# A change to a kernel

A Trainium2 kernel in raw Bass. Each change is traced through the code before it is run; then its result is given, and at the end why.

## The inputs

From the reference program:

~~~python
kernel_name = 'mk_adj_preln_d1_adj_r2_9be7b9'
_drawn_inputs = setup_inputs
def setup_inputs(seed: int=0):
    np.random.seed(seed)
    _w = jnp.asarray
    def _rec_inputs():
        import jax
        import jax.numpy as jnp
        _gk = jax.random.key(seed)
        x = -0.0002928 + 1 * jax.random.normal(jax.random.fold_in(_gk, 1), (8192, 256), jnp.float32)
        _a = jax.random.bernoulli(jax.random.fold_in(_gk, 2), 0.000244141, (8192, 8192))
        _a = jnp.logical_or(_a, jnp.swapaxes(_a, -1, -2))
        _a = jnp.logical_or(_a, jnp.eye(8192, dtype=bool))
        adj = _a.astype(jnp.int32)
        return (x, adj)
    x, adj = _rec_inputs()
    def _L0_gnn_setup():
        import jax, jax.numpy as jnp
        import numpy as np
        N = 4096
        IN_F = 256
        OUT_F = 256
        ALPHA = 0.2
        key = jax.random.key(seed)
        k1, k2, k3, k4, k5 = jax.random.split(key, 5)
        inp = jax.random.normal(k1, (N, IN_F), dtype=jnp.float32)
        adj = jax.random.randint(k2, (N, N), 0, 2, dtype=jnp.int32)
        W1 = jax.random.normal(k3, (IN_F, OUT_F), dtype=jnp.float32) * (1.0 / np.sqrt(IN_F))
        b1 = jnp.zeros((OUT_F,), dtype=jnp.float32)
        a = jax.random.normal(k4, (2 * OUT_F,), dtype=jnp.float32) * (1.0 / np.sqrt(2 * OUT_F))
        a1 = a[:OUT_F]
        a2 = a[OUT_F:]
        b2 = jnp.zeros((), dtype=jnp.float32)
        return {'inp': inp, 'adj': adj, 'W1': W1, 'b1': b1, 'a1': a1, 'a2': a2, 'b2': b2}
    _L0_gnn_all = _L0_gnn_setup()
    _L0_gnn_in = {k: v for k, v in _L0_gnn_all.items() if k in ('W1', 'b1', 'a1', 'a2', 'b2')}
    del _L0_gnn_all
    return {'x': x, 'adj': adj, 'L0_gnn_W1': _L0_gnn_in['W1'], 'L0_gnn_b1': _L0_gnn_in['b1'], 'L0_gnn_a1': _L0_gnn_in['a1'], 'L0_gnn_a2': _L0_gnn_in['a2'], 'L0_gnn_b2': _L0_gnn_in['b2']}
def setup_inputs(seed=0):
    import zlib
    import numpy as np
    out = dict(_drawn_inputs(seed))
    spreads = {'L0_gnn_b1': (0.0, 0.1)}
    factors = {'L0_gnn_a1': 2.805}
    for name, (base, spread) in spreads.items():
        noise = np.random.default_rng([zlib.crc32(name.encode()), seed]).standard_normal(out[name].shape)
        drawn = base * np.exp(spread * noise) if base else spread * noise
        out[name] = jnp.asarray(drawn.astype(out[name].dtype))
    for name, factor in factors.items():
        out[name] = (out[name] * factor).astype(out[name].dtype)
    return out
~~~

## The kernel

This version passes the check below. Parts that the changes do not touch are left out, as marked.

~~~python
import numpy as np
import concourse.bass as bass
from concourse import mybir
from contextlib import ExitStack
F32, BF16, I32, I16 = mybir.dt.float32, mybir.dt.bfloat16, mybir.dt.int32, mybir.dt.int16
ALU = mybir.AluOpType
ACT = mybir.ActivationFunctionType
AX = mybir.AxisListType.X
RMAX = bass.bass_isa.ReduceOp.max
P = 128
N, D = 8192, 256
KD = D // P
BITS = 8
PACK_ROWS = P * BITS
PACKS = N // PACK_ROWS
TILES = N // P
TPP = TILES // PACKS
STEP_COLS = N // TPP
SUB = 512
SEGS = 8
SLOTS = P // 2
PAIRS = TPP
GROUP_COLS = 2
WORD = 2 << BITS
EMPTY = (1 << BITS) - 1
LOWEST = 0.5 - EMPTY
S2, ONE = D, D + 1
S1 = D + 1
ROW = D + 1
WIDE = D + 2
ALPHA = 0.2
EPS = 1e-5
MASKED = -1000000000000.0
SPREAD = 60.0
BATCH = 2
BATCHES = TILES // BATCH
# ... lines 37 to 42 stand in the diff
    def __init__(self, eng, sem, passed, start=0):
        self.eng, self.sem, self.passed, self.n = eng, sem, passed, start
    def link(self, instruction, apart=False):
        instruction.then_inc(self.sem, 1)
        self.n = self.n + 1
        if apart:
            wait_apart(self.eng, self.sem, self.n, self.passed)
        else:
            self.eng.wait_ge(self.sem, self.n)
def wait_apart(eng, sem, value, passed):
    eng.wait_ge(sem, value)
    eng.sem_inc(passed, 1)
def gat_kernel(nc, x, adj, W1, b1, a1, a2, b2, out):
    ctx = ExitStack()
    with ctx:
        def sb(name, shape, dt=F32):
            return ctx.enter_context(nc.sbuf_tensor(name, shape, dt))
        def sem(name):
            return ctx.enter_context(nc.semaphore(name))
        table = nc.dram_tensor("table", (N, ROW), F32, kind="Internal").ap()
# ... lines 63 to 70 stand in the diff
        row_bit = sb("row_bit", [P, 2, PAIRS, BITS], I32)
        bit_mask = sb("bit_mask", [P, BITS], I32)
        top8 = sb("top8", [P, 2, SEGS, 8])
        winners = sb("winners", [P, TPP, SEGS * 8])
        slots = sb("slots", [P, SLOTS])
        slots_twice = sb("slots_twice", [P, 2, SLOTS])
# ... lines 77 to 84 stand in the diff
        x_again = sb("x_again", [P, 2, D])
        result = sb("result", [P, 2, D])
        recip = sb("recip", [P, 2])
        density = sb("density", [P, TILES])
        full = sb("full", [P, 2, PACKS])
        x_in = sb("x_in", [P, X_RING, BATCH, D])
        normed = sb("normed", [P, 2, BATCH, D])
        acts_t = sb("acts_t", [P, 2, KD, BATCH * P])
        stats = sb("stats", [P, 2, BATCH, 6])
        mean_var = sb("mean_var", [P, 2, BATCH, 2])
        std = sb("std", [P, 2, BATCH])
        rstd = sb("rstd", [P, 2, BATCH])
        w_ext = sb("w_ext", [P, KD, WIDE])
        bias_ext = sb("bias_ext", [P, WIDE])
        a_rows = sb("a_rows", [P, 2, D])
        b2_col = sb("b2_col", [P, 1])
        product = sb("product", [P, D])
        u1_rep = sb("u1_rep", [P, KD, P])
        s_cols = sb("s_cols", [P, TILES, 2])
        ident = sb("ident", [P, P])
        ident_bf = sb("ident_bf", [P, P], BF16)
        scaled = sb("scaled", [P, BITS, P], BF16)
# ... lines 107 to 110 left out
        bounds = sb("bounds", [P, 2])
        checks = sb("checks", [P, 8])
        flag_f = sb("flag_f", [P, 1])
        flag = sb("flag", [P, 1], I32)
        ps = ctx.enter_context(nc.psum_tensor("ps", [P, 8, SUB], F32))
        sums = [ps[:, 2 * q:2 * q + 2, :].rearrange("p k c -> p (k c)") for q in range(2)]
        slots_ps = ps[:, 6, 0:P]
        out_ps = [ps[:, 4 + q, 0:WIDE] for q in range(2)]
        h_ps = ps[:, 4:4 + BATCH, 0:WIDE]
        s1_ps = ps[:, 6, 0:BATCH * P]
        turned = ps[:, 7, :]
        adj_in = [sem(f"adj_in{i}") for i in range(4)]
        signs_done = sem("signs_done")
        packs_done = sem("packs_done")
        sums_read = sem("sums_read")
        winners_kept = sem("winners_kept")
        slots_ready = sem("slots_ready")
# ... lines 128 to 134 stand in the diff
        pv_done = sem("pv_done")
        recip_ready = sem("recip_ready")
        acts_done = sem("acts_done")
        x_again_in = [sem(f"x_again_in{i}") for i in range(2)]
        result_ready = sem("result_ready")
        out_stored = [sem(f"out_stored{i}") for i in range(2)]
# ... lines 141 to 146 left out
        x_in_sem = [sem(f"x_in{i}") for i in range(X_RING)]
# ... lines 148 to 157 left out
        normed_ready = sem("normed_ready")
        turned_ready = sem("turned_ready")
# ... lines 160 to 166 stand in the diff
        checks_ready = sem("checks_ready")
        checks_done = sem("checks_done")
        flag_ready = sem("flag_ready")
        passed = sem("passed")
# ... lines 171 to 188 left out
        adj_v = adj.rearrange("(b g t) (o s c) -> b o s g t c", g=P, t=BITS, s=2, c=SUB)
        x_batch = x.rearrange("(m i p) f -> m p i f", i=BATCH, p=P)
# ... lines 191 to 204 stand in the diff
        block = ctx.enter_context(nc.Block())
        def general_loads(sp):
            sp.wait_ge(g_s2, 1)
            sp.dma_start(s2_dram, product[0:TILES, 0:P]).then_inc(g_s2_stored, 16)
            sp.wait_ge(g_s2_stored, 16)
            sp.dma_start(g_s2b, s2_dram.rearrange("(o i) p -> o (i p)", o=1).broadcast_to([P, N])).then_inc(g_s2_in, 16)
            with sp.Fori(0, TILES) as i:
                wait_apart(sp, g_scores, i + 1, passed)
                wait_apart(sp, g_stored, 16 * i + 16, passed)
                sp.dma_start(g_row, adj.rearrange("(i p) n -> i p n", p=P)[i]).then_inc(g_row_in, 16)
                sp.dma_start(x_again[:, 0, :], x_tile[i]).then_inc(g_row_in, 16)
                with sp.Fori(0, TILES // JB) as jb:
                    wait_apart(sp, g_part, i * TILES + jb * JB + 1, passed)
                    sp.dma_start(g_h, table_jb[jb][:, :, 0:D]).then_inc(g_h_in, 16)
                wait_apart(sp, g_result, i + 1, passed)
                sp.dma_start(out_tile[i], result[:, 0, :]).then_inc(g_stored, 16)
            wait_apart(sp, g_stored, 16 * TILES + 16, passed)
        def general_scalar(act):
            with act.Fori(0, TILES) as i:
# ... lines 224 to 227 left out
        def general_tensor(pe):
            nc.tensor.transpose(ps[0:TILES, 0, 0:P], s_cols[:, :, 0], ident[:, :]).then_inc(g_turn, 1)
            with pe.Fori(0, TILES) as i:
                with pe.Fori(0, TILES // JB) as jb:
                    for jj in range(JB):
# ... lines 233 to 236 left out
                        pe.wait_ge(g_h_in, 16 * (i * (TILES // JB) + jb + 1))
                        nc.tensor.matmul(ps[:, 2, 0:D], g_blk_t, g_h[:, jj, :], start=True, stop=True).then_inc(g_part, 1)
        def general_vector(dve):
            dve.sem_inc(g_scores, 1)
            dve.sem_inc(g_stored, 16)
            dve.sem_inc(g_part, 1)
            dve.wait_ge(g_turn, 1)
            nc.vector.tensor_copy(product[0:TILES, 0:P], ps[0:TILES, 0, 0:P]).then_inc(g_s2, 1)
            dve.wait_ge(g_s2_in, 16)
            with dve.Fori(0, TILES) as i:
                order = Order(dve, g_order, passed, i * GENERAL_LINKS)
                dve.wait_ge(g_row_in, 32 * i + 32)
                dve.wait_ge(g_part, i * TILES + 1)
# ... lines 250 to 255 left out
                order.link(nc.vector.reduce_max(checks[:, 3:4], g_e, AX))
                order.link(nc.vector.memset(g_acc, 0.0))
                nc.vector.tensor_scalar(checks[:, 1:2], checks[:, 3:4], -1.0, None, ALU.mult).then_inc(g_scores, 1)
                wait_apart(dve, g_exps, i + 1, passed)
                order.link(nc.vector.reciprocal(checks[:, 4:5], checks[:, 2:3]), apart=True)
                with dve.Fori(0, TILES // JB) as jb:
                    for jj in range(JB):
                        u = i * TILES + jb * JB + jj
                        nc.vector.tensor_copy(g_blk, g_e[:, bass.ds((jb * JB + jj) * P, P)]).then_inc(g_block, 1)
# ... lines 265 to 267 left out
                        nc.vector.tensor_tensor(g_acc, g_acc, ps[:, 2, 0:D], ALU.add).then_inc(g_added, 1)
                        dve.wait_ge(g_added, u + 1)
                dve.wait_ge(g_stored, 16 * i + 16)
                order.link(nc.vector.tensor_scalar(relu_out[:, 0, :], g_acc, checks[:, 4:5], 0.0, ALU.mult, ALU.max))
                nc.vector.tensor_scalar(exp_out[:, 0, :], g_acc, checks[:, 4:5], 0.0, ALU.mult, ALU.min).then_inc(g_low, 1)
                dve.wait_ge(g_exp_out, i + 1)
                order.link(nc.vector.scalar_tensor_tensor(exp_out[:, 0, :], exp_out[:, 0, :], -1.0, relu_out[:, 0, :],
                                                          ALU.add, ALU.add))
                nc.vector.tensor_tensor(result[:, 0, :], exp_out[:, 0, :], x_again[:, 0, :], ALU.add).then_inc(g_result, 1)
        def is_first_pack(b):
            return isinstance(b, int) and b == 0
# ... lines 279 to 312 stand in the diff
            sp.dma_start(a_rows[:, 0, :], a1.rearrange("(o f) -> o f", o=1).broadcast_to([P, D])).then_inc(params_in, 16)
# ... lines 314 to 332 stand in the diff
                general_loads(sp)
            sp.nop()
        @block.gpsimd
        def _(pool):
            pool.memset(ident[:, :], 0.0).then_inc(ident_ready, 1)
            pool.iota(column[:, :], pattern=[[1, N]], base=0, channel_multiplier=0).then_inc(pool_consts, 1)
# ... lines 339 to 367 stand in the diff
            pool.tensor_copy(flag[:, :], flag_f[:, :]).then_inc(flag_ready, 1)
        @block.scalar
        def _(act):
            act.sem_inc(acts_done, 2)
            act.sem_inc(signs_done, 4)
            def load_x(u, ring):
# ... lines 374 to 384 stand in the diff
                act.wait_ge(h_ready, u + 1)
                nc.scalar.activation(acts_t[:, q, :, :].rearrange("p k c -> p (k c)"), turned, ACT.Relu)\
                    .then_inc(acts_t_ready, 1)
            def deviation(u, q):
# ... lines 389 to 415 stand in the diff
                act.wait_ge(result_ready, t + 1)
                act.dma_start(x_again[:, q, :], x_tile[t]).then_inc(x_again_in[q], 16)
            def exponents(t, q):
                act.wait_ge(logits_ready, t + 1)
                nc.scalar.activation(exps[:, q, :], logits[:, q, :], ACT.Exp, bias=zero_col[:, :]).then_inc(exps_ready, 1)
            def normalise(t, q):
                act.wait_ge(recip_ready, t + 1)
                nc.scalar.activation(relu_out[:, q, :], out_ps[q][:, 0:D], ACT.Relu, scale=recip[:, q:q + 1])
                nc.scalar.activation(exp_out[:, q, :], out_ps[q][:, 0:D], ACT.Exp, bias=zero_col[:, :],
                                     scale=recip[:, q:q + 1]).then_inc(acts_done, 1)
            def store(t, q):
                act.wait_ge(result_ready, t + 3)
                act.dma_start(out_tile[t], result[:, q, :]).then_inc(out_stored[q], 16)
            for u in range(X_RING):
                load_x(u, u)
            deviation(0, 0)
            all_steps(act, step, lambda b: None)
            for p in range(2):
                act.wait_ge(out_stored[p], 16 * (TILES // 2) + 16)
# ... lines 435 to 439 left out
        @block.tensor
        def _(pe):
# ... lines 442 to 448 stand in the diff
                pe.wait_ge(normed_ready, u + 1)
                pe.wait_ge(acts_t_ready, u + 1)
                for k in range(KD):
                    for i in range(BATCH):
                        last = nc.tensor.transpose(turned[:, (k * BATCH + i) * P:(k * BATCH + i + 1) * P],
                                                   normed[:, q, i, k * P:(k + 1) * P], ident[:, :])
                last.then_inc(turned_ready, 1)
            def project(u, q):
                pe.wait_ge(acts_t_ready, u + 2)
                pe.wait_ge(h_read, u + 1)
                for k in range(KD):
                    nc.tensor.matmul(s1_ps, u1_rep[:, k, :], acts_t[:, q, k, :], start=(k == 0), stop=(k == KD - 1))
                for i in range(BATCH):
                    for k in range(KD):
                        last = nc.tensor.matmul(h_ps[:, i, :], acts_t[:, q, k, i * P:(i + 1) * P], w_ext[:, k, :],
                                                start=(k == 0), stop=(k == KD - 1))
                last.then_inc(h_ready, 1)
            def add_signs(k, p):
                pe.wait_ge(sums_read, k + 1)
                for s in range(2):
                    pe.wait_ge(signs_done, 2 * k + s + 5)
                    for t in range(BITS):
                        last = nc.tensor.matmul(sums[p][:, s * SUB:(s + 1) * SUB], scaled[:, t, :], signs[:, s, t, :],
                                                start=(t == 0), stop=(t == BITS - 1))
                    last.then_inc(packs_done, 1)
            def turn_slots(b):
# ... lines 475 to 505 stand in the diff
            with pe.If(needed != 0):
                general_tensor(pe)
            pe.nop()
        @block.vector
        def _(dve):
            dve.sem_inc(h_read, 1)
            for q in range(2):
                dve.sem_inc(out_stored[q], 16)
            dve.sem_inc(sums_read, 2)
            dve.sem_inc(result_ready, 2)
            dve.sem_inc(acts_t_ready, 1)
# ... lines 517 to 519 left out
            nc.vector.memset(weights[:, :, :, :], 0.0)
            for t in range(BITS):
                nc.vector.memset(bit_mask[:, t:t + 1], 2 << t)
            dve.wait_ge(ident_ready, 2)
            for t in range(BITS):
                nc.vector.tensor_scalar(scaled[:, t, :], ident[:, :], float(1 << t), None, ALU.mult)\
                    .then_inc(scaled_ready, 1)
            dve.wait_ge(params_in, 80)
            setup = Order(dve, setup_order, passed)
            for c, a in ((S2, 1), (S1, 0)):
                for k in range(KD):
                    setup.link(nc.vector.tensor_tensor(product[:, :], w_ext[:, k, 0:D], a_rows[:, a, :], ALU.mult))
                    setup.link(nc.vector.reduce_sum(w_ext[:, k, c:c + 1], product[:, :], AX))
                setup.link(nc.vector.tensor_tensor(product[:, :], bias_ext[:, 0:D], a_rows[:, a, :], ALU.mult))
                setup.link(nc.vector.reduce_sum(bias_ext[:, c:c + 1], product[:, :], AX))
            setup.link(nc.vector.tensor_tensor(bias_ext[:, S1:S1 + 1], bias_ext[:, S1:S1 + 1], b2_col[:, :], ALU.add))
# ... lines 536 to 542 stand in the diff
                wait_apart(dve, stats_order, u + 1, passed)
# ... lines 544 to 551 stand in the diff
                dve.wait_ge(rstd_order, u + 1)
                dve.wait_ge(turned_ready, u + 1)
                for i in range(BATCH):
# ... lines 555 to 566 stand in the diff
                    nc.vector.tensor_scalar(
                        s1_half[rows, bass.ds(u * BATCH, BATCH), :].rearrange("p i (q t) -> p (i q) t", t=BITS),
# ... lines 569 to 589 stand in the diff
            def list_step(k, o, p):
                dve.wait_ge(packs_done, 2 * k + 4)
                nc.vector.scalar_tensor_tensor(key[:, p, :], sums[p], LOWEST, column[:, bass.ds(o * STEP_COLS, STEP_COLS)],
                                               ALU.is_gt, ALU.mult).then_inc(key_order, 1)
                dve.wait_ge(key_order, k + 1)
                nc.vector.scalar_tensor_tensor(key[:, p, :], key[:, p, :], float(WORD), sums[p], ALU.mult, ALU.add)\
                    .then_inc(sums_read, 1)
                wait_apart(dve, sums_read, k + 3, passed)
                by_seg = key[:, p, :].rearrange("p (c s) -> p s c", s=SEGS)
                for s in range(SEGS):
                    last = nc.vector.max(top8[:, p, s, :], by_seg[:, s, :])
                last.then_inc(top8_order, 1)
            def keep_winners(k, o, p):
                dve.wait_ge(top8_order, k + 1)
                nc.vector.tensor_copy(winners[:, bass.ds(o, 1), :].rearrange("p o c -> p (o c)"),
                                      top8[:, p, :, :].rearrange("p s c -> p (s c)")).then_inc(winners_kept, 1)
            def list_pack(b):
                order = Order(dve, pack_order, passed, b * PACK_LINKS)
                flat_w = winners[:, :, :].rearrange("p o c -> p (o c)")
                dve.wait_ge(winners_kept, TPP * b + TPP)
                order.link(nc.vector.reduce_max(full[:, 0, bass.ds(b, 1)],
                                                flat_w.rearrange("p (n e) -> p n e", e=8)[:, :, 7], AX), apart=True)
                for r in range(SLOTS // 8):
                    order.link(nc.vector.max(slots[:, 8 * r:8 * r + 8], flat_w), apart=True)
                    if r < SLOTS // 8 - 1:
                        order.link(nc.vector.match_replace(flat_w, slots[:, 8 * r:8 * r + 8], flat_w, -1e6), apart=True)
                nc.vector.tensor_copy(full[:, 1, bass.ds(b, 1)], slots[:, SLOTS - 1:SLOTS])
                nc.vector.tensor_scalar(
                    slots_twice[:, :, :], slots[:, :].rearrange("p (o c) -> p o c", o=1).broadcast_to([P, 2, SLOTS]),
                    float(EMPTY), None, ALU.add).then_inc(slots_ready, 1)
                dve.wait_ge(slots_turned, b + 1)
                for g in range(GROUP_COLS):
                    rows = slice(g * SLOTS, (g + 1) * SLOTS)
                    order.link(nc.vector.tensor_copy(words[rows, b, :],
                                                     slots_ps[rows, :].rearrange("p (n g) -> p n g", g=GROUP_COLS)[:, :, g]))
                order.link(nc.vector.tensor_scalar(words_less[:, :], words[:, b, :], -1.0, None, ALU.add))
# ... lines 626 to 642 stand in the diff
                    .broadcast_to([P, PAIRS, BITS]),
                    bit_mask[:, :].rearrange("p (o t) -> p o t", o=1).broadcast_to([P, PAIRS, BITS]),
                    ALU.bitwise_and).then_inc(bits_order, 1)
            def make_weights(t, q):
                dve.wait_ge(exps_ready, t + 1)
                dve.wait_ge(bits_order, t + 1)
                dve.wait_ge(pv_done, t + 1)
                for g in range(GROUP_COLS):
                    rows = slice(g * SLOTS, (g + 1) * SLOTS)
                    nc.vector.scalar_tensor_tensor(
                        diagonal(weights[rows, q, :, :].rearrange("p i c -> p (i c)"), g * BITS, P + GROUP_COLS * BITS),
                        row_bit[rows, q, :, :], 0.0,
                        exps[rows, q, :].rearrange("p (i t) -> p i t", t=BITS), ALU.is_gt, ALU.mult)\
                        .then_inc(weights_ready, 1)
            def invert(t, q):
                dve.wait_ge(pv_done, t + 3)
                nc.vector.tensor_copy(density[:, bass.ds(t, 1)], out_ps[q][:, ONE:ONE + 1])
                nc.vector.reciprocal(recip[:, q:q + 1], out_ps[q][:, ONE:ONE + 1]).then_inc(recip_ready, 1)
# ... lines 661 to 687 stand in the diff
                    invert(t - 1, 1 - q)
                if real(t, b):
# ... lines 690 to 696 stand in the diff
                    end_projection()
                list_pack(b)
            take_stats(0, 0, 0)
            dve.wait_ge(pool_consts, 1)
            all_steps(dve, step, pack_end)
            after = Order(dve, setup_order, passed, setup.n)
            after.link(nc.vector.reduce_max(checks[:, 2:3], full[:, :, :].rearrange("p a b -> p (a b)"), AX))
            after.link(nc.vector.tensor_scalar(checks[:, 2:3], checks[:, 2:3], LOWEST, None, ALU.is_gt))
            after.link(nc.vector.tensor_reduce(checks[:, 3:4], density[:, :], AX, ALU.min))
            after.link(nc.vector.tensor_scalar(checks[:, 3:4], checks[:, 3:4], 0.0, None, ALU.is_le))
            after.link(nc.vector.tensor_tensor(checks[:, 4:5], bounds[:, 0:1], bounds[:, 1:2], ALU.add))
            after.link(nc.vector.tensor_scalar(checks[:, 4:5], checks[:, 4:5], SPREAD, None, ALU.is_gt))
            after.link(nc.vector.tensor_tensor(checks[:, 5:6], checks[:, 2:3], checks[:, 3:4], ALU.max))
            nc.vector.tensor_tensor(checks[:, 0:1], checks[:, 5:6], checks[:, 4:5], ALU.max).then_inc(checks_ready, 1)
            dve.wait_ge(flag_ready, 1)
            needed = dve.value_load(flag[0:1, 0:1], min_val=0, max_val=1)
            with dve.If(needed != 0):
# ... lines 714 to 720 stand in the diff
    ap = flat[:, start:start + BITS].rearrange("p (o t) -> p o t", o=1)
    dims = [list(d) for d in ap.ap]
    return bass.AP(tensor=ap.tensor, offset=ap.offset, ap=[dims[0], [step, PAIRS], [1, BITS]])
_INS = ["x", "adj", "L0_gnn_W1", "L0_gnn_b1", "L0_gnn_a1", "L0_gnn_a2", "L0_gnn_b2"]
def kernel(**inputs):
# ... lines 726 to 735 left out
    out = nc.dram_tensor("out", (N, D), F32, kind="ExternalOutput").ap()
    gat_kernel(nc, *args, out)
    return _run(nc, [arrays], core_ids=[0]).results[0]["out"]
~~~

## The check

Each version is built for the chip and then run in the instruction-level simulator with its race detector on. The run must end, and the outputs must be finite and agree with the reference within bounds. A version can fail by a data race, a semaphore race, a deadlock, NaN or inf, wrong values, a read of memory that it has not written, or a refusal by the build. The simulator fills memory that was never written with NaN and refuses most reads of bytes that still belong to an earlier tile.

## Change 1, to the kernel above

~~~diff
--- before.py
+++ after.py
@@ -37,6 +37,7 @@
 BPS = BATCHES // TPP
 X_RING = 4
 STEPS = TILES
+RING = 4
 LAG = 9
 JB = 8
 class Order:
@@ -63,8 +64,8 @@
         s2_dram = nc.dram_tensor("s2_dram", (TILES, P), F32, kind="Internal").ap()
         adj_sb = sb("adj_sb", [P, 4, BITS, SUB], I32)
         signs = sb("signs", [P, 2, BITS, SUB], BF16)
-        gathered = sb("gathered", [P, 2, PAIRS, WIDE])
-        s1_max = sb("s1_max", [P, 2, TILES, SLOTS])
+        gathered = sb("gathered", [P, RING, PAIRS, WIDE])
+        s1_half = sb("s1_half", [P, TILES, SLOTS])
         column = sb("column", [P, N], I16)
         key = sb("key", [P, 2, STEP_COLS])
         weights = sb("weights", [P, 2, PAIRS, P])
@@ -77,8 +78,9 @@
         words = sb("words", [P, PACKS, SLOTS], I32)
         words_less = sb("words_less", [P, SLOTS], I32)
         index = sb("index", [P, PACKS, SLOTS], I32)
-        index_now = sb("index_now", [P, 2, PAIRS], I32)
+        index_now = sb("index_now", [P, RING, PAIRS], I32)
         logits = sb("logits", [P, 2, PAIRS * BITS])
+        bound = sb("bound", [P, 2, PAIRS * BITS])
         exps = sb("exps", [P, 2, PAIRS * BITS])
         relu_out = sb("relu_out", [P, 2, D])
         exp_out = sb("exp_out", [P, 2, D])
@@ -128,7 +130,7 @@
         slots_turned = sem("slots_turned")
         index_ready = sem("index_ready")
         index_copied = sem("index_copied")
-        rows_in = [sem(f"rows_in{i}") for i in range(2)]
+        rows_in = [sem(f"rows_in{i}") for i in range(RING)]
         logits_ready = sem("logits_ready")
         exps_ready = sem("exps_ready")
         weights_ready = sem("weights_ready")
@@ -160,7 +162,7 @@
         acts_t_ready = sem("acts_t_ready")
         h_ready = sem("h_ready")
         h_read = sem("h_read")
-        table_stored = [sem(f"table_stored{i}") for i in range(2)]
+        table_stored = [sem(f"table_stored{i}") for i in range(RING)]
         extremes_ready = sem("extremes_ready")
         bounds_ready = sem("bounds_ready")
         attend_ready = sem("attend_ready")
@@ -191,14 +193,12 @@
         table_batch = table.rearrange("(m i p) f -> m p i f", i=BATCH, p=P)
         x_tile = x.rearrange("(k p) f -> k p f", p=P)
         out_tile = out.rearrange("(k p) f -> k p f", p=P)
-        h_sb = [gathered[:, q, 0:BATCH, :] for q in range(2)]
-        s1_half = s1_max[:, 0, :, :]
-        m_half = s1_max[:, 1, :, :]
+        h_sb = [gathered[:, q, 0:BATCH, :] for q in range(RING)]
         flat = adj_sb[:, :, :, :].rearrange("p a t c -> p (a t c)")
         g_row, g_rowf = flat[:, 0:N], flat[:, 0:N].bitcast(F32)
         g_e = flat[:, N:2 * N].bitcast(F32)
-        g_s2b = s1_max[:, :, :, :].rearrange("p a t c -> p (a t c)")
-        g_h = gathered[:, :, :, :].rearrange("p a t c -> p (a t c)")[:, 0:JB * D].rearrange("p (j f) -> p j f", j=JB)
+        g_s2b = gathered[:, :, :, :].rearrange("p a t c -> p (a t c)")[:, 0:N]
+        g_h = s1_half[:, :, :].rearrange("p t c -> p (t c)")[:, 0:JB * D].rearrange("p (j f) -> p j f", j=JB)
         g_blk, g_blk_t = weights[:, 0, 0, :], weights[:, 0, 1, :]
         g_acc = weights[:, 1, 0:2, :].rearrange("p a c -> p (a c)")
         table_jb = table.rearrange("(b j p) f -> b p j f", j=JB, p=P)
@@ -279,34 +279,22 @@
         def real(tile, b):
             return not is_first_pack(b) and (not isinstance(tile, int) or 0 <= tile < TILES)
         def all_steps(eng, step, pack_end):
-            step(0, 0, 0, 0)
-            with eng.Fori(0, TPP // 2 - 1) as j:
-                step(2 * j + 1, 0, 2 * j + 1, 1)
-                step(2 * j + 2, 0, 2 * j + 2, 0)
-            step(TPP - 1, 0, TPP - 1, 1)
-            pack_end(0)
-            for o in range(4):
-                step(TPP + o, 1, o, o % 2)
-            with eng.Fori(2, TPP // 2) as j:
-                for p in range(2):
-                    step(2 * j + p + TPP, 1, 2 * j + p, p)
-            pack_end(1)
+            def body(k, b, o):
+                for i in range(RING):
+                    step(k + i, b, o + i, i)
+            for b in range(2):
+                for g in range(TPP // RING):
+                    body(b * TPP + g * RING, b, g * RING)
+                pack_end(b)
             with eng.Fori(2, PACKS) as b:
-                for p in range(2):
-                    step(b * TPP + p, b, p, p)
-                with eng.Fori(1, TPP // 2) as j:
-                    for p in range(2):
-                        step(b * TPP + 2 * j + p, b, 2 * j + p, p)
+                with eng.Fori(0, TPP // RING) as g:
+                    body(b * TPP + g * RING, b, g * RING)
                 pack_end(b)
-            for p in range(2):
-                step(STEPS + p, None, p, p)
-            with eng.Fori(1, TPP // 2) as j:
-                for p in range(2):
-                    step(2 * j + p + STEPS, None, 2 * j + p, p)
-            for o in range(4):
-                step(STEPS + TPP + o, None, TPP + o, o % 2)
-        def pair_value(t, q, per_use, uses=1):
-            return (t - q) * (per_use // 2) + uses * per_use
+            with eng.Fori(0, TPP // RING) as g:
+                body(g * RING + STEPS, None, 0)
+            body(STEPS + TPP, None, 0)
+        def ring_value(t, i, per_use, ring=RING, uses=1):
+            return (t - i) * (per_use // ring) + uses * per_use
         @block.sync
         def _(sp):
             sp.dma_start(w_ext[:, :, 0:D], W1.rearrange("(k p) f -> p k f", p=P)).then_inc(params_in, 16)
@@ -314,19 +302,13 @@
             sp.dma_start(a_rows[:, 1, :], a2.rearrange("(o f) -> o f", o=1).broadcast_to([P, D])).then_inc(params_in, 16)
             sp.dma_start(bias_ext[:, 0:D], b1.rearrange("(o f) -> o f", o=1).broadcast_to([P, D])).then_inc(params_in, 16)
             sp.dma_start(b2_col[:, :], b2.broadcast_to([P, 1])).then_inc(params_in, 16)
-            def step(k, b, o, p):
-                if b is None:
-                    return
-                for s in range(2):
-                    i = 2 * p + s
-                    wait_apart(sp, signs_done, 2 * k + s + 1, passed)
-                    sp.dma_start(adj_sb[:, i, :, :], adj_v[b, o, s]).then_inc(adj_in[i], 16)
-            def step_loops():
-                with sp.Fori(0, PACKS) as b:
-                    with sp.Fori(0, TPP // 2) as j:
-                        for p in range(2):
-                            step(b * TPP + 2 * j + p, b, 2 * j + p, p)
-            step_loops()
+            with sp.Fori(0, PACKS) as b:
+                with sp.Fori(0, TPP // 2) as j:
+                    for p in range(2):
+                        for s in range(2):
+                            i = 2 * p + s
+                            wait_apart(sp, signs_done, b * 16 + 4 * j + i + 1, passed)
+                            sp.dma_start(adj_sb[:, i, :, :], adj_v[b, 2 * j + p, s]).then_inc(adj_in[i], 16)
             sp.wait_ge(flag_ready, 1)
             needed = sp.value_load(flag[0:1, 0:1], min_val=0, max_val=1)
             with sp.If(needed != 0):
@@ -339,29 +321,29 @@
             pool.wait_ge(ident_ready, 1)
             pool.affine_select(out=ident[:, :], in_=ident[:, :], compare_op=ALU.not_equal, fill=1.0, base=0,
                                pattern=[[-1, P]], channel_multiplier=1).then_inc(ident_ready, 1)
-            with pool.Fori(0, BATCHES // 2) as m:
-                for q in range(2):
-                    wait_apart(pool, h_read, 2 * m + q + 2, passed)
-                    pool.dma_start(table_batch[2 * m + q], h_sb[q][:, :, 0:ROW]).then_inc(table_stored[q], 16)
+            with pool.Fori(0, BATCHES // RING) as m:
+                for q in range(RING):
+                    wait_apart(pool, h_read, RING * m + q + 2, passed)
+                    pool.dma_start(table_batch[RING * m + q], h_sb[q][:, :, 0:ROW]).then_inc(table_stored[q], 16)
             pool.wait_ge(extremes_ready, 1)
             pool.partition_all_reduce(bounds[:, :], extremes[:, :], P, RMAX).then_inc(bounds_ready, 1)
-            for q in range(2):
-                pool.wait_ge(table_stored[q], 16 * (BATCHES // 2))
+            for q in range(RING):
+                pool.wait_ge(table_stored[q], 16 * (BATCHES // RING))
             pool.wait_ge(attend_ready, 1)
             with pool.Fori(0, PACKS) as b:
                 wait_apart(pool, index_ready, b + 1, passed)
-                with pool.Fori(0, TPP // 2) as j:
-                    for p in range(2):
-                        k = b * TPP + 2 * j + p
-                        pool.wait_ge(pv_done, k + 1)
-                        pool.tensor_copy(index_now[:, p, :], index[:, b, bass.ds((2 * j + p) * PAIRS, PAIRS)])\
+                with pool.Fori(0, TPP // RING) as g:
+                    for i in range(RING):
+                        t = b * TPP + g * RING + i
+                        pool.wait_ge(pv_done, t + 1)
+                        pool.tensor_copy(index_now[:, i, :], index[:, b, bass.ds((g * RING + i) * PAIRS, PAIRS)])\
                             .then_inc(index_copied, 1)
-                        wait_apart(pool, index_copied, k + 1, passed)
+                        wait_apart(pool, index_copied, t + 1, passed)
                         for q in range(PAIRS):
                             pool.indirect_dma_start(
-                                out=gathered[:, p, q, 0:ROW], out_offset=None, in_=table,
-                                in_offset=bass.IndirectOffsetOnAxis(ap=index_now[:, p, q:q + 1], axis=0),
-                                bounds_check=N - 1, oob_is_err=False).then_inc(rows_in[p], 16)
+                                out=gathered[:, i, q, 0:ROW], out_offset=None, in_=table,
+                                in_offset=bass.IndirectOffsetOnAxis(ap=index_now[:, i, q:q + 1], axis=0),
+                                bounds_check=N - 1, oob_is_err=False).then_inc(rows_in[i], 16)
             pool.wait_ge(checks_ready, 1)
             pool.partition_all_reduce(flag_f[:, :], checks[:, 0:1], P, RMAX).then_inc(checks_done, 1)
             pool.wait_ge(checks_done, 1)
@@ -374,11 +356,11 @@
                 act.dma_start(x_in[:, ring, :, :], x_batch[u]).then_inc(x_in_sem[ring], 16)
             def take_signs(k, p, s):
                 i = 2 * p + s
-                act.wait_ge(adj_in[i], pair_value(k, p, 16))
+                act.wait_ge(adj_in[i], ring_value(k, p, 16, 2))
                 act.wait_ge(packs_done, 2 * k + s + 1)
                 nc.scalar.activation(signs[:, s, :, :], adj_sb[:, i, :, :], ACT.Sign,
                                      bias=below[:, :]).then_inc(signs_done, 1)
-            def slot(u, q, ring, last):
+            def slot(u, q, last):
                 if not last:
                     deviation(u + 1, 1 - q)
                 act.wait_ge(turned_ready, u + 3)
@@ -389,27 +371,26 @@
                 act.wait_ge(var_ready, u + 1)
                 nc.scalar.activation(std[:, q, :], mean_var[:, q, :, 1], ACT.Sqrt, bias=eps_col[:, :])\
                     .then_inc(std_ready, 1)
-            def step(k, b, o, p):
-                t = k - (LAG + 1)
-                if real(t, b):
-                    act_exps = (t, (p + LAG + 1) % 2)
+            def step(k, b, o, i):
+                p = i % 2
                 if b is not None:
                     take_signs(k, p, 0)
+                t, q = k - (LAG + 1), (i - (LAG + 1)) % 2
                 if real(t, b):
-                    exponents(*act_exps)
+                    exponents(t, q)
                 if b is not None:
                     take_signs(k, p, 1)
                 if is_first_pack(b):
-                    for i in range(BPS):
-                        last = isinstance(k, int) and BPS * k + i == BATCHES - 1
-                        slot(k * BPS + i, i % 2, i, last)
-                        if not (isinstance(k, int) and BPS * k + i + X_RING >= BATCHES):
-                            load_x(k * BPS + i + X_RING, i)
-                t, q = k - (LAG + 2), (p + LAG + 2) % 2
+                    for n in range(BPS):
+                        u = k * BPS + n
+                        slot(u, n % 2, u == BATCHES - 1)
+                        if u + X_RING < BATCHES:
+                            load_x(u + X_RING, n)
+                t, q = k - (LAG + 2), (i - (LAG + 2)) % 2
                 if real(t, b):
                     fetch_x(t, q)
                     normalise(t, q)
-                t, q = k - (LAG + 3), (p + LAG + 3) % 2
+                t, q = k - (LAG + 3), (i - (LAG + 3)) % 2
                 if real(t, b):
                     store(t, q)
             def fetch_x(t, q):
@@ -442,7 +423,7 @@
             pe.sem_inc(turned_ready, 2)
             pe.sem_inc(h_ready, 2)
             pe.sem_inc(packs_done, 2)
-            pe.sem_inc(pv_done, 2)
+            pe.sem_inc(pv_done, RING)
             pe.wait_ge(ident_ready, 2)
             pe.wait_ge(scaled_ready, BITS)
             def turn(u, q):
@@ -475,31 +456,30 @@
                 pe.wait_ge(slots_ready, b + 1)
                 nc.tensor.transpose(slots_ps, slots_twice[:, :, :].rearrange("p a c -> p (a c)"), ident[:, :])\
                     .then_inc(slots_turned, 1)
-            def weigh(t, q):
+            def weigh(t, q, ring):
                 pe.wait_ge(weights_ready, 2 * t + 2)
                 pe.wait_ge(acts_done, t + 1)
                 for i in range(PAIRS):
-                    last = nc.tensor.matmul(out_ps[q], weights[:, q, i, :], gathered[:, q, i, :],
+                    last = nc.tensor.matmul(out_ps[q], weights[:, q, i, :], gathered[:, ring, i, :],
                                             start=(i == 0), stop=(i == PAIRS - 1))
                 last.then_inc(pv_done, 1)
-            def step(k, b, o, p):
+            def step(k, b, o, i):
                 if b is not None:
-                    add_signs(k, p)
-                if isinstance(o, int) and o == 0 and not is_first_pack(b):
-                    turn_slots(PACKS - 1 if b is None else b - 1)
+                    add_signs(k, i % 2)
                 if is_first_pack(b):
-                    for i in range(BPS):
-                        u = k * BPS + i
-                        turn(u, i % 2)
-                        if not (isinstance(u, int) and u == 0):
-                            project(u - 1, 1 - i % 2)
-                t, q = k - (LAG + 1), (p + LAG + 1) % 2
+                    for n in range(BPS):
+                        u = k * BPS + n
+                        turn(u, n % 2)
+                        if u > 0:
+                            project(u - 1, 1 - n % 2)
+                t = k - (LAG + 1)
                 if real(t, b):
-                    weigh(t, q)
+                    weigh(t, (i - (LAG + 1)) % 2, (i - (LAG + 1)) % RING)
             def pack_end(b):
                 if is_first_pack(b):
                     project(BATCHES - 1, (BATCHES - 1) % 2)
                     pe.wait_ge(h_read, BATCHES + 1)
+                turn_slots(b)
             all_steps(pe, step, pack_end)
             pe.wait_ge(flag_ready, 1)
             needed = pe.value_load(flag[0:1, 0:1], min_val=0, max_val=1)
@@ -536,7 +516,7 @@
             for k in range(KD):
                 setup.link(nc.vector.tensor_copy(u1_rep[:, k, :], w_ext[:, k, S1:S1 + 1].broadcast_to([P, P])))
             def take_stats(u, q, ring):
-                dve.wait_ge(x_in_sem[ring], ring_value(u, ring))
+                dve.wait_ge(x_in_sem[ring], ring_value(u, ring, 16))
                 for i in range(BATCH):
                     last = nc.vector.bn_stats(stats[:, q, i, :], x_in[:, ring, i, :])
                 last.then_inc(stats_order, 1)
@@ -544,8 +524,6 @@
                 for i in range(BATCH):
                     last = nc.vector.bn_aggr(mean_var[:, q, i, :], stats[:, q, i, :])
                 last.then_inc(var_ready, 1)
-            def ring_value(u, ring):
-                return (u - ring) * (16 // X_RING) + 16
             def norm(u, q, ring):
                 dve.wait_ge(std_ready, u + 1)
                 nc.vector.reciprocal(rstd[:, q, :], std[:, q, :]).then_inc(rstd_order, 1)
@@ -555,12 +533,12 @@
                     last = nc.vector.tensor_scalar(normed[:, q, i, :], x_in[:, ring, i, :], mean_var[:, q, i, 0:1],
                                                    rstd[:, q, i:i + 1], ALU.subtract, ALU.mult)
                 last.then_inc(normed_ready, 1)
-            def take_rows(u, q):
+            def take_rows(u, ring):
                 dve.wait_ge(h_ready, u + 3)
-                if not (isinstance(u, int) and u < 2):
-                    dve.wait_ge(table_stored[q], pair_value(u, q, 16, uses=0))
+                if u >= RING:
+                    dve.wait_ge(table_stored[ring], ring_value(u, ring, 16, uses=0))
                 nc.vector.tensor_tensor(
-                    h_sb[q], h_ps, bias_ext[:, :].rearrange("p (o f) -> p o f", o=1).broadcast_to([P, BATCH, WIDE]),
+                    h_sb[ring], h_ps, bias_ext[:, :].rearrange("p (o f) -> p o f", o=1).broadcast_to([P, BATCH, WIDE]),
                     ALU.add).then_inc(rows_order, 1)
                 for g in range(GROUP_COLS):
                     rows = slice(g * SLOTS, (g + 1) * SLOTS)
@@ -569,21 +547,17 @@
                         s1_ps[rows, :].rearrange("p (n g t) -> p n g t", g=GROUP_COLS, t=BITS)[:, :, g, :],
                         bias_ext[rows, S1:S1 + 1], None, ALU.add)
                 dve.wait_ge(rows_order, u + 1)
-                nc.vector.tensor_copy(s_cols[:, bass.ds(u * BATCH, BATCH), :], h_sb[q][:, :, S2:S2 + 2]).then_inc(h_read, 1)
+                nc.vector.tensor_copy(s_cols[:, bass.ds(u * BATCH, BATCH), :], h_sb[ring][:, :, S2:S2 + 2]).then_inc(h_read, 1)
             def end_projection():
-                take_rows(BATCHES - 2, 0)
-                take_rows(BATCHES - 1, 1)
+                take_rows(BATCHES - 2, (BATCHES - 2) % RING)
+                take_rows(BATCHES - 1, (BATCHES - 1) % RING)
                 dve.wait_ge(h_read, BATCHES + 1)
                 setup.link(nc.vector.reduce_max(extremes[:, 0:1], s_cols[:, :, 0], AX))
                 setup.link(nc.vector.tensor_reduce(checks[:, 1:2], s_cols[:, :, 0], AX, ALU.min))
                 nc.vector.tensor_scalar(extremes[:, 1:2], checks[:, 1:2], -1.0, None, ALU.mult).then_inc(extremes_ready, 1)
                 dve.wait_ge(bounds_ready, 1)
-                flat_s1 = s1_half.rearrange("p i c -> p (i c)")
-                flat_m = m_half.rearrange("p i c -> p (i c)")
-                setup.link(nc.vector.tensor_scalar(flat_m, flat_s1, bounds[:, 0:1], None, ALU.add))
-                setup.link(nc.vector.scalar_tensor_tensor(flat_m, flat_m, ALPHA, flat_m, ALU.mult, ALU.max))
-                for q in range(2):
-                    dve.wait_ge(table_stored[q], 16 * (BATCHES // 2))
+                for q in range(RING):
+                    dve.wait_ge(table_stored[q], 16 * (BATCHES // RING))
                 setup.link(nc.vector.memset(gathered[:, :, :, 0:D], 0.0))
                 setup.link(nc.vector.memset(gathered[:, :, :, S2:S2 + 1], -1e30))
                 nc.vector.memset(gathered[:, :, :, ONE:ONE + 1], 1.0).then_inc(attend_ready, 1)
@@ -626,17 +600,18 @@
                 nc.vector.tensor_scalar(index[:, b, :], words_less[:, :], WORD.bit_length() - 1, None,
                                         ALU.logical_shift_right).then_inc(index_ready, 1)
             words_by_tile = words[:, :, :].rearrange("p b (i q) -> p (b i) q", q=PAIRS)
-            def make_logits(t, q):
+            def make_logits(t, q, ring):
                 order = Order(dve, logits_order, passed, t * LOGITS_LINKS)
-                dve.wait_ge(rows_in[q], pair_value(t, q, 16 * PAIRS))
-                lg = logits[:, q, :]
+                lg, bd, s1 = logits[:, q, :], bound[:, q, :], s1_half[:, bass.ds(t, 1), :]
+                order.link(nc.vector.tensor_scalar(bd, s1.rearrange("p o c -> p (o c)"), bounds[:, 0:1], None, ALU.add))
+                order.link(nc.vector.scalar_tensor_tensor(bd, bd, ALPHA, bd, ALU.mult, ALU.max))
+                dve.wait_ge(rows_in[ring], ring_value(t, ring, 16 * PAIRS))
                 order.link(nc.vector.tensor_tensor(
                     lg.rearrange("p (i t) -> p i t", t=BITS),
-                    s1_half[:, bass.ds(t, 1), :].rearrange("p o (i t) -> p (o i) t", t=BITS),
-                    gathered[:, q, :, S2:S2 + 1].broadcast_to([P, PAIRS, BITS]), ALU.add))
+                    s1.rearrange("p o (i t) -> p (o i) t", t=BITS),
+                    gathered[:, ring, :, S2:S2 + 1].broadcast_to([P, PAIRS, BITS]), ALU.add))
                 order.link(nc.vector.scalar_tensor_tensor(lg, lg, ALPHA, lg, ALU.mult, ALU.max))
-                nc.vector.tensor_tensor(lg, lg, m_half[:, bass.ds(t, 1), :].rearrange("p o c -> p (o c)"),
-                                        ALU.subtract).then_inc(logits_ready, 1)
+                nc.vector.tensor_tensor(lg, lg, bd, ALU.subtract).then_inc(logits_ready, 1)
                 nc.vector.tensor_tensor(
                     row_bit[:, q, :, :],
                     words_by_tile[:, bass.ds(t, 1), :].rearrange("p o i -> p (o i)").rearrange("p (i o) -> p i o", o=1)
@@ -661,27 +636,26 @@
             def finish(t, q):
                 order = Order(dve, finish_order, passed, t * FINISH_LINKS)
                 dve.wait_ge(acts_done, t + 3)
-                dve.wait_ge(x_again_in[q], pair_value(t, q, 16))
-                dve.wait_ge(out_stored[q], pair_value(t, q, 16))
+                dve.wait_ge(x_again_in[q], ring_value(t, q, 16, 2))
+                dve.wait_ge(out_stored[q], ring_value(t, q, 16, 2))
                 nc.vector.tensor_scalar(exp_out[:, q, :], exp_out[:, q, :], 1.0, -1.0, ALU.min, ALU.add)
                 order.link(nc.vector.tensor_tensor(relu_out[:, q, :], relu_out[:, q, :], x_again[:, q, :], ALU.add))
                 nc.vector.tensor_tensor(result[:, q, :], relu_out[:, q, :], exp_out[:, q, :], ALU.add)\
                     .then_inc(result_ready, 1)
-            def step(k, b, o, p):
-                t, q = k - LAG, (p + LAG) % 2
+            def step(k, b, o, i):
+                p, t, q = i % 2, k - LAG, (i - LAG) % 2
                 if real(t, b):
-                    make_logits(t, q)
+                    make_logits(t, q, (i - LAG) % RING)
                 if is_first_pack(b):
-                    for i in range(BPS):
-                        u = k * BPS + i
-                        if not (isinstance(u, int) and u == BATCHES - 1):
-                            take_stats(u + 1, 1 - i % 2, (i + 1) % X_RING)
-                        norm(u, i % 2, i)
-                        if not (isinstance(u, int) and u < 2):
-                            take_rows(u - 2, i % 2)
-                        if i == 1:
+                    for n in range(BPS):
+                        u = k * BPS + n
+                        if u + 1 < BATCHES:
+                            take_stats(u + 1, 1 - n % 2, (n + 1) % X_RING)
+                        norm(u, n % 2, n)
+                        if u >= 2:
+                            take_rows(u - 2, (n - 2) % RING)
+                        if n == 1:
                             list_step(k, o, p)
-                    keep_winners(k, o, p)
                 elif b is not None:
                     list_step(k, o, p)
                 if real(t - 1, b):
@@ -690,7 +664,7 @@
                     make_weights(t, q)
                 if real(t - 2, b):
                     finish(t - 2, q)
-                if b is not None and not is_first_pack(b):
+                if b is not None:
                     keep_winners(k, o, p)
             def pack_end(b):
                 if is_first_pack(b):
@@ -714,7 +688,7 @@
                 general_vector(dve)
             dve.nop()
 PACK_LINKS = 1 + (SLOTS // 8) + (SLOTS // 8 - 1) + GROUP_COLS + 1
-LOGITS_LINKS = 2
+LOGITS_LINKS = 4
 FINISH_LINKS = 1
 GENERAL_LINKS = 11
 def diagonal(flat, start, step):
~~~

### Trace

1. Hunks in order.
- `RING = 4` is new.
- `gathered` grows to 4 slots. `s1_max` (two halves) becomes `s1_half`, and `g_s2b` and `g_h` swap their hosts.
- `index_now` has 4 slots, and `bound` is new, [P, 2, 64].
- `rows_in` and `table_stored` have 4 semaphores each.
- `all_steps` becomes groups of four steps, with packs 0 and 1 unrolled. `pair_value` becomes `ring_value`.
- SP: the adjacency loop is written inline.
- Pool: table stores and gathers use ring 4.
- ACT: index arithmetic changes.
- PE: `pe.sem_inc(pv_done, 2)` becomes `pe.sem_inc(pv_done, RING)`, `weigh` gets a `ring`, and `turn_slots` moves to `pack_end`.
- DVE: `take_rows` uses ring 4, `m_half` is dropped for a per-tile `bound`, `LOGITS_LINKS` goes from 2 to 4, and `keep_winners` always comes at the end of the step.

2. Loop shape. TILES = 64, PACKS = 8, TPP = 8, BATCHES = 32, BPS = 4. Pack 0 gives k = 0..7, so u = 0..31. Pack 1 gives k = 8..15. The `Fori` over 2..7 gives k = 16..63. The tail gives k = 64..71, then 72..75. `real` uses t = k - 9: k = 8 gives -1 and is skipped, k = 9 gives tile 0, and k = 72 gives 63. The store uses k - 12, so k = 75 gives 63. All tiles are covered.

3. Are the parities right? For i = 0, k = 12: t = 3, q = (0-9)%2 = 1 and ring = (0-9)%4 = 3. PE runs `weigh` of t = k - 10 = 2 with q = 0 and ring (-10)%4 = 2. They agree.

4. Table stores. `take_rows(4, 0)` waits for `table_stored[0]` ≥ (4-0)*4 + 0 = 16, the first store of that slot. u = 31, slot 3 waits for 28*4 = 112, seven stores. Pool waits for `h_read` ≥ RING*m+q+2, which with the seed of 1 means u+1 reads finished. Before the memsets, DVE waits for 16*8 = 128 on all four semaphores. Closed. The three memsets cover columns 0..255, 256 and 257, so all of `gathered` is written.

5. Gathers. `ring_value(t, ring, 128)` is (t-i)*32+128: 128 for tile 0, 256 for tile 4, 2048 for tile 60. Each is a full total of eight DMAs times the uses. Pool waits for `pv_done` ≥ t+1. With seed 4 that means t-3 completed calls, so `weigh(t-4)` is done, which is exactly the last reader of slot t%4. The old gathers that read `index_now` slot i have landed, since that weigh followed `rows_in`. The gather ring is sound, and the seed suits this waiter.

6. `pv_done` has other waiters. Do they suit the new seed? These lines are in the kernel and in no hunk:
- `make_weights`: `dve.wait_ge(pv_done, t + 1)`.
- `invert`: `dve.wait_ge(pv_done, t + 3)`.
The hunk offsets on either side (626→600 plus one line, then 661→636) confirm that nothing between them changed.

7. `invert(t)` with seed 2: t+3 meant t+1 completions, so `weigh(t)` was finished. With seed 4 it means t-1 completions, so only `weigh(t-2)` is known finished. For tile 0 the threshold is 3 and the semaphore already stands at 4 from the preamble. For tile 10 it is 13, which is met with nine weighs done (0..8). For tile 63 it is 66, met with 62 done.

8. Does another wait order `weigh(0)` before `invert(0)`? DVE step k = 10 runs `make_logits(1)`, then `list_step(10)`, then `invert(0, 0)`. `list_step(10)` waits for `packs_done` ≥ 24, seed 2 plus 22, which is `add_signs(10)`. PE step 10 is `add_signs(10)` and then `weigh(0)`, so the weigh comes after the matmul that DVE waited for. `make_logits` waits for `rows_in`, and that Pool work needs only older weighs. `make_weights(0)` ran earlier and feeds the weigh; it does not follow it. Nothing on DVE waits for `weigh(0)`.

9. The bytes: `weigh(0)` writes `out_ps[0]`, `ps[:, 4, 0:258]`, in eight matmuls. `invert(0)` reads `out_ps[q][:, ONE:ONE + 1]`, column 257 of bank 4, for `density` and `recip`. A TensorE write and a VectorE read meet in the same bank and quadrants unordered. The Trainium skill's PSUM page makes this a collision that the hardware does not arbitrate. ACT inherits the fault: `normalise(0)` waits only for `recip_ready` ≥ 1, so it reads bank 4 unordered with the matmuls too.

10. `make_weights(t)`, at DVE step t+9, writes `weights[:, q]`, last read by `weigh(t-2)` at PE step t+8. Its own wait now proves only `weigh(t-4)`. In packs 1..7 `list_step(t+9)` waits for a later `add_signs`, and the Trainium skill says matmuls complete in program order, so that closes there. In the tail no `list_step` runs: for t = 57 (k = 66), threshold 58 means 54 completions, so `weigh(55)` may still be reading. This is a second hole, met later.

11. `turn_slots(b)` in `pack_end`: it needs `slots_ready` b+1 from DVE's `list_pack(b)`, which needs `winners_kept` 8b+8 from finished steps, and DVE then waits for `slots_turned`. No cycle. Bank 6 is free of `s1_ps` because PE waited for `h_read` ≥ 33.

12. `make_logits` has four links, matching `LOGITS_LINKS = 4`. `bound` is written by the first link before being read. `s1_half` and `bounds` come from the projection end.

13. Space: `gathered` +16512 bytes, `s1` -16384, `bound` +512, `index_now` +64, a net 704 bytes per partition. Some allocations are left out, so the total cannot be formed; growth is small. Aliases: `gathered` holds 4*8*258 = 8256 words against 8192 needed, and `s1_half` holds 4096 against 2048.

14. Weighing: the ring and loop changes hold, but raising the `pv_done` seed by two leaves the `invert` threshold two short. The first unordered pair is `weigh(0)` against `invert(0)` on PSUM bank 4, on every schedule. Wrong or non-finite reciprocals could follow, but the race should be met first. The tail hazard on `weights` comes later. The forecast is a data race.

Verdict before the run: it fails with a data race (chance of passing: 3 in 100).

### Result

The version failed with a data race.

~~~text
PsumBankConflict: PSUM bank conflict (core 0): DVE READ(ps) and the earlier PE WRITE(ps) both use PSUM bank 4, partitions 0-31, and nothing orders them: the earlier instruction is PE instruction #505 and engine DVE is only synchronized with PE instructions through #497.
Prior Instruction I-1750 :  PE Matmult out=[dt.float32@ps_set+2048:[[4096, 128], [1, 258]]] in=[dt.float32@gathered_set+1806:[[8256, 128], [1, 258]], dt.float32@weights_set+896:[[2048, 128], [1, 128]]] start_tensor_calc=False stop_tensor_calc=True tile_size=(128, 128) tile_position=(0, 0)  update:S[pv_done]++1
Current Instruction I-3265 : DVE TensorCopy wait:S[pv_done]>=3 out=[dt.float32@density_set:[[64, 128], [1, 1]]] in=[dt.float32@ps_set+2305:[[4096, 128], [1, 1]]] 
~~~

## Trying a fix

Steps 7 to 9 found it: PE #505 is the last of `weigh(0)`'s eight matmuls, DVE is synchronized through #497, and `invert(0)` waits for `pv_done` >= 3 against a seed of 4. Step 10's `make_weights` slip is the same. Pool needs that seed, so both DVE thresholds rise by two.

~~~diff
--- before.py
+++ after.py
@@ -622,5 +622,5 @@
                 dve.wait_ge(exps_ready, t + 1)
                 dve.wait_ge(bits_order, t + 1)
-                dve.wait_ge(pv_done, t + 1)
+                dve.wait_ge(pv_done, t + RING - 1)
                 for g in range(GROUP_COLS):
                     rows = slice(g * SLOTS, (g + 1) * SLOTS)
@@ -631,5 +631,5 @@
                         .then_inc(weights_ready, 1)
             def invert(t, q):
-                dve.wait_ge(pv_done, t + 3)
+                dve.wait_ge(pv_done, t + RING + 1)
                 nc.vector.tensor_copy(density[:, bass.ds(t, 1)], out_ps[q][:, ONE:ONE + 1])
                 nc.vector.reciprocal(recip[:, q:q + 1], out_ps[q][:, ONE:ONE + 1]).then_inc(recip_ready, 1)
~~~

With seed 4, `t + 5` in `invert` proves t+1 weighs and `t + 3` in `make_weights` proves t-1, as before the change. Neither wait closes a cycle: `weigh(t)` needs only `make_weights(t)` from DVE step t+9, and `invert(t)` comes at step t+10. The last threshold is 68, exactly 4 plus 64. No space is added. What remains is a second fault in the new ring or loops, or in a left-out line; the recount shows none. Chance of passing: 90 in 100.

The patched version passed the check.

The run confirms that both raised thresholds together satisfy the race detector without a deadlock; it was not run on a chip. They restore the proof of the seed of 2 and give up no part of the change. The `make_weights` line had no run of its own. The forecast's "needs only `make_weights(t)`" is false: `weigh(t)` also waits for `acts_done` at t + 1, hence `normalise(t-2)`, which still closes no cycle.

## Why change 1 failed

The rule is the Trainium skill's, in "PSUM — Partial Sum Buffer": a TensorE write and a VectorE read of one bank and quadrant must be kept apart by a semaphore. The hardware does not arbitrate, and colliding reads mostly return wrong data. In the earlier kernel the seed of 2 protected `invert`, because 3 then required one finished weigh. Without that wait `recip` may also precede the complete sum, so a chip would be harmed.

The trace in hindsight. The forecast of a data race was right. Step 7 decided it with the new threshold arithmetic, and step 8 ruled out other orderings before `invert(0)`. One sentence in step 8 is too wide as worded: "Nothing on DVE waits for `weigh(0)`". It holds up to `invert(0)`. Later, `list_step(11)` waits for `packs_done` 26, the end of `add_signs(11)`, which PE issues after `weigh(0)`, and `invert(2)` waits for 5, the seed plus `weigh(0)`.

The failing result settles the `invert` pair. Step 10's tail hazard on `weights` was never reported by a run, since the earlier race came first; its arithmetic for tile 57 holds. The patched version closes it with `t + RING - 1`, giving t - 1 finished calls. Step 9's ACT collision was not reported separately either; the same `invert` wait closes it through `recip_ready`. Step 13 left the space total open because allocations are left out.

To carry over. When a change raises a semaphore's initial credit for a deeper ring, list every wait on that semaphore and recompute how many real completions each threshold proves, including waits in lines outside the diff whose buffers kept their old depth.
